# A change to a kernel

A Trainium2 kernel in raw Bass for eight cores. Each change is traced through the code before it is run; then its result is given, and at the end why.

## The inputs

From the reference program:

~~~python
kernel_name = 'mk_prb_d1_jaxref_1024_896dfb'
def setup_inputs(seed: int = 0):
    np.random.seed(seed)
    _w = jnp.asarray
    def _L0_attn_setup():
        import jax, jax.numpy as jnp
        import numpy as np
        D_MODEL = 1024
        B, S = (4, 4096)
        def _linear_scan(x_scan, a):
            def combine(l, r):
                al, xl = l
                ar, xr = r
                return (al * ar, ar * xl + xr)
            _, h = jax.lax.associative_scan(combine, (a, x_scan), axis=1)
            return h
        key = jax.random.key(seed)
        ks = jax.random.split(key, 4)
        scale = 1.0 / np.sqrt(D_MODEL)
        return {'x': jax.random.normal(ks[0], (B, S, D_MODEL), dtype=jnp.float32), 'Wg': jax.random.normal(ks[1], (D_MODEL, D_MODEL), dtype=jnp.float32) * scale, 'bg': jnp.zeros((D_MODEL,), dtype=jnp.float32), 'Wv': jax.random.normal(ks[2], (D_MODEL, D_MODEL), dtype=jnp.float32) * scale, 'bv': jnp.zeros((D_MODEL,), dtype=jnp.float32), 'Wd': jax.random.normal(ks[3], (D_MODEL, D_MODEL), dtype=jnp.float32) * scale, 'bd': jnp.ones((D_MODEL,), dtype=jnp.float32)}
    _L0_attn_in = _L0_attn_setup()
    def _L0_ffn_setup():
        import jax, jax.numpy as jnp
        import numpy as np
        HIDDEN = 1024
        INNER = 4096
        def _weight_quant(w):
            scale = 1.0 / jnp.clip(jnp.mean(jnp.abs(w)), 1e-05)
            wq = jnp.clip(jnp.round(w * scale), -1.0, 1.0) / scale
            return w + jax.lax.stop_gradient(wq - w)
        def _act_quant(x):
            scale = 127.0 / jnp.clip(jnp.max(jnp.abs(x), axis=-1, keepdims=True), 1e-05)
            xq = jnp.clip(jnp.round(x * scale), -128.0, 127.0) / scale
            return x + jax.lax.stop_gradient(xq - x)
        def _bitlinear(x, w):
            return jnp.einsum('bsi,oi->bso', _act_quant(x), _weight_quant(w))
        key = jax.random.key(seed)
        k0, k1, k2, k3 = jax.random.split(key, 4)
        x = jax.random.normal(k0, (4, 2048, HIDDEN), dtype=jnp.float32)
        w_gate = jax.random.normal(k1, (INNER, HIDDEN), dtype=jnp.float32) / np.sqrt(HIDDEN)
        w_up = jax.random.normal(k2, (INNER, HIDDEN), dtype=jnp.float32) / np.sqrt(HIDDEN)
        w_down = jax.random.normal(k3, (HIDDEN, INNER), dtype=jnp.float32) / np.sqrt(INNER)
        return {'x': x, 'w_gate': w_gate, 'w_up': w_up, 'w_down': w_down}
    _L0_ffn_in = _L0_ffn_setup()
    _d = {
        "L0_attn_x": _L0_attn_in["x"],
        "L0_attn_Wg": _L0_attn_in["Wg"],
        "L0_attn_bg": _L0_attn_in["bg"],
        "L0_attn_Wv": _L0_attn_in["Wv"],
        "L0_attn_bv": _L0_attn_in["bv"],
        "L0_attn_Wd": _L0_attn_in["Wd"],
        "L0_attn_bd": _L0_attn_in["bd"],
        "L0_ffn_w_gate": _L0_ffn_in["w_gate"],
        "L0_ffn_w_up": _L0_ffn_in["w_up"],
        "L0_ffn_w_down": _L0_ffn_in["w_down"],
    }
    _x0 = _d["L0_attn_x"]
    _d["L0_attn_x"] = jax.random.normal(jax.random.fold_in(jax.random.key(seed), 1), (8, 4096, 1024), dtype=_x0.dtype)
    del _x0
    return _d
~~~

## The kernel

This version passes the check below.

~~~python
import numpy as np
import concourse.bass as bass
import concourse.mybir as mybir
from concourse.bass_utils import run_bass_kernel_spmd
from contextlib import ExitStack
F32 = mybir.dt.float32
BF16 = mybir.dt.bfloat16
FP8 = mybir.dt.float8e4
I32 = mybir.dt.int32
AF = mybir.ActivationFunctionType
OP = mybir.AluOpType
AX = mybir.AxisListType
MAGIC = 12582912.0
RSQRT_SEED = 1597463007.0
T_TOK = 4096
D = 1024
INNER = 4096
TB = 512
NB = T_TOK // TB
NT = T_TOK // 128
EPS = 1e-5
SB0 = 16512
A0 = SB0
B0 = A0 + 32768
C0 = B0 + 32768
D0 = C0 + 32768
E0 = D0 + 65536
class Sem:
    def __init__(self, name):
        self.name = name
        self.h = None
        self.n = 0
class Line:
    def __init__(self, sem):
        self.sem = sem
        self.code = []
        self.passed = {}
    def need(self, toks):
        for tok in toks:
            if tok is None:
                continue
            sem, val = tok
            if self.passed.get(sem.name, 0) < val:
                self.passed[sem.name] = val
                self.code.append(lambda e, _s=sem, _v=val: e.wait_ge(_s.h, _v))
    def do(self, build, *toks):
        self.need(toks)
        sem = self.sem
        sem.n += 1
        self.code.append(lambda e, _b=build, _s=sem: _b(e).then_inc(_s.h, 1))
        return (sem, sem.n)
    def plain(self, build, *toks):
        self.need(toks)
        self.code.append(lambda e, _b=build: _b(e))
    def dma(self, sem, build, *toks):
        self.need(toks)
        sem.n += 16
        self.code.append(lambda e, _b=build, _s=sem: _b(e).then_inc(_s.h, 16))
        return (sem, sem.n)
    def run(self, e):
        for f in self.code:
            f(e)
def build_program():
    nc = bass.Bass("TRN2", target_bir_lowering=False)
    d_x = nc.dram_tensor("x", [T_TOK, D], F32, kind="ExternalInput").ap()
    d_xT = nc.dram_tensor("xT", [NB, 8, 128, TB], F32, kind="ExternalInput").ap()
    d_wa = nc.dram_tensor("wattn", [24, 128, 1024], F32, kind="ExternalInput").ap()
    d_w = [nc.dram_tensor(n, [16, 128, 2048], F32, kind="ExternalInput").ap()
           for n in ("wgate", "wup", "wdown")]
    d_bias = nc.dram_tensor("biasT", [128, 24], F32, kind="ExternalInput").ap()
    d_cst = nc.dram_tensor("consts", [128, 4], F32, kind="ExternalInput").ap()
    d_idf = nc.dram_tensor("identf", [128, 128], F32, kind="ExternalInput").ap()
    d_ones = nc.dram_tensor("ones", [128, 128], F32, kind="ExternalInput").ap()
    d_out = nc.dram_tensor("out", [NB, 8, 128, TB], F32, kind="ExternalOutput").ap()
    d_hT = nc.dram_tensor("scr_hT", [NB, 8, 128, TB], F32, kind="Internal").ap()
    es = ExitStack()
    def at(name, shape, dt, off):
        return nc.alloc_sbuf_tensor_at(name, shape, dt, offset=off)
    with es:
        Wq = [at("Wgq", [128, 16384 * 2], FP8, A0), at("Wuq", [128, 16384 * 2], FP8, B0),
              at("Wdq", [128, 16384 * 2], FP8, C0)]
        wa_stage = [at(f"wast{j}", [128, 1024], F32, C0 + j * 4096) for j in range(8)]
        wq_stage = [at(f"wqst{j}", [128, 2048], F32, C0 + j * 8192) for j in range(4)]
        wq_stage16 = [at(f"wqsh{j}", [128, 2048], BF16, C0 + j * 8192) for j in range(4)]
        wd_stage = [at(f"wdst{j}", [128, 2048], F32, D0 + 32768 + j * 8192) for j in range(4)]
        wd_stage16 = [at(f"wdsh{j}", [128, 2048], BF16, D0 + 32768 + j * 8192) for j in range(4)]
        Wa = at("Wa", [128, 24 * 1024], BF16, D0)
        xnT = [at(f"xnT{j}", [128, 8, TB], BF16, D0 + 49152 + j * 8192) for j in range(2)]
        qT = [at(f"qT{j}", [128, 32, TB], BF16, D0 + j * 32768) for j in range(2)]
        o = E0
        xs_off = [o, o + 4096]
        o += 8192
        tr = [at(f"tr{j}", [128, 1024], BF16, o + j * 2048) for j in range(3)]
        o += 6144
        xqT_off = o
        xqT = [at(f"xqT{j}", [128, 8, 128], BF16, o + j * 2048) for j in range(2)]
        o += 4096
        hx = [at(f"hx{j}", [128, TB], F32, o + j * 2048) for j in range(4)]
        xt = hx[2:4]
        o += 8192
        bc_off = o
        bc = at("bc", [128, TB], F32, o)
        o += 2048
        H_off = o
        H = at("H", [128, INNER], F32, o)
        o += 16384
        xin = [at("xin0", [128, D], F32, xs_off[0]), at("xin1", [128, D], F32, xs_off[1]),
               at("xin2", [128, D], F32, H_off + 8192), at("xin3", [128, D], F32, H_off + 12288)]
        sg = [at("sg0", [128, TB], F32, H_off), at("sg1", [128, TB], F32, H_off + 2048)]
        th = [at("th0", [128, TB], F32, H_off + 4096), at("th1", [128, TB], F32, xqT_off + 2048)]
        sd = [at("sd0", [128, TB], F32, H_off + 6144), at("sd1", [128, TB], F32, bc_off)]
        sm = {"o": o}
        def small(name, cols, dt=F32):
            t = at(name, [128, cols], dt, sm["o"])
            sm["o"] += -(-cols * 4 // 32) * 32
            return t
        idf = small("idf", 128)
        ones = small("ones_sb", 128)
        diag = small("diag", 128)
        bias = small("bias", 24)
        cst = small("cst", 4)
        carry = small("carry", 8)
        mv = at("mv", [128, NT, 2], F32, sm["o"])
        sm["o"] += NT * 8
        rstd = small("rstd", NT)
        bn = at("bn", [128, 4, 12], F32, sm["o"])
        sm["o"] += 192
        ve = small("ve", 4)
        n1 = small("n1", 4)
        n2 = small("n2", 4)
        acc = small("acc", 48)
        wsc = small("wsc", 24)
        dx = small("dx", 4)
        q_s = small("q_s", 16)
        dpall = small("dpall", NT)
        assert sm["o"] <= 229344, sm["o"]
        pb = [nc.alloc_psum_tensor(f"pb{j}", [128, 512], F32) for j in range(8)]
        sems = {}
        def sem(name):
            s = Sem(name)
            s.h = es.enter_context(nc.semaphore(name))
            sems[name] = s
            return s
        G = sem("G")
        pe, dve, act = Line(sem("PE_s")), Line(sem("DVE_s")), Line(sem("ACT_s"))
        sp, pool = Line(None), Line(None)
        XL = [sem(f"XL{j}") for j in range(4)]
        WL = [sem(f"WL{j}") for j in range(8)]
        UL = [sem(f"UL{j}") for j in range(4)]
        DL = [sem(f"DL{j}") for j in range(4)]
        TR = [sem(f"TR{j}") for j in range(3)]
        HS = [sem(f"HS{j}") for j in range(4)]
        HL = [sem(f"HL{j}") for j in range(2)]
        XT = [sem(f"XT{j}") for j in range(2)]
        OS = [sem(f"OS{j}") for j in range(2)]
        C_MAGIC = cst[:, 0:1]
        C_NMAGIC1 = cst[:, 1:2]
        for dst, src in ((cst, d_cst), (bias, d_bias), (idf, d_idf), (ones, d_ones)):
            pool.dma(G, lambda e, o=dst, i=src: e.dma_start(out=o[:], in_=i))
        consts_in = (G, G.n)
        ring = {"n": 0, "free": [None, None, None]}
        def turn(fill, out_ap, *out_free):
            j = ring["n"] % 3
            ring["n"] += 1
            full = fill(tr[j], ring["free"][j])
            tok = sp.dma(TR[j], lambda e, o=out_ap, i=tr[j]: e.dma_start_transpose(o, i[:]),
                         full, *out_free)
            ring["free"][j] = tok
            return tok
        x_free = [None] * 4
        x_full = {}
        xnT_full = {}
        xnT_free = {}
        def load_x(i, j):
            x_full[i] = sp.dma(XL[j], lambda e, o=xin[j], i_=d_x[i * 128:(i + 1) * 128, :]:
                               e.dma_start(out=o[:], in_=i_), x_free[j])
        bn_done = {}
        def stats(i, j):
            t = i % 4
            a = dve.do(lambda e, o=bn[:, t, 0:6], i_=xin[j][:, 0:512]: e.bn_stats(o, i_), x_full[i])
            b = dve.do(lambda e, o=bn[:, t, 6:12], i_=xin[j][:, 512:1024]: e.bn_stats(o, i_))
            bn_done[i] = dve.do(lambda e, o=mv[:, i, :], i_=bn[:, t, :]: e.bn_aggr(o, i_), a, b)
        rstd_done = {}
        def newton(b):
            var4 = mv[:, 4 * b:4 * b + 4, 1]
            y = rstd[:, 4 * b:4 * b + 4]
            yi = y.bitcast(I32)
            t = dve.do(lambda e: e.tensor_scalar(ve[:], var4, EPS, None, OP.add), bn_done[4 * b + 3])
            t = dve.do(lambda e: e.tensor_scalar(n1[:].bitcast(I32), ve[:].bitcast(I32), 1, None, OP.logical_shift_right), t)
            t = dve.do(lambda e: e.tensor_scalar(yi, n1[:].bitcast(I32), -1.0, RSQRT_SEED, OP.mult, OP.add), t)
            for _ in range(3):
                t = dve.do(lambda e: e.tensor_tensor(n1[:], y, y, OP.mult), t)
                t = dve.do(lambda e: e.scalar_tensor_tensor(n2[:], n1[:], -0.5, ve[:], OP.mult, OP.mult), t)
                t = dve.do(lambda e: e.scalar_tensor_tensor(y, n2[:], 1.5, y, OP.add, OP.mult), t)
            rstd_done[b] = t
        def norm(i, j):
            b, t = divmod(i, 4)
            def fill(tile, free):
                tok = dve.do(lambda e, o=tile, i_=xin[j], m=mv[:, i, 0:1], r=rstd[:, i:i + 1]:
                             e.tensor_scalar(o[:], i_[:], m, r, OP.subtract, OP.mult),
                             rstd_done[b], free)
                x_free[j] = tok
                return tok
            tok = turn(fill, xnT[b % 2][:, :, t * 128:(t + 1) * 128], xnT_free.get(b - 2))
            xnT_full.setdefault(b, []).append(tok)
        wa_full = {}
        wa_free = {}
        wa_cast = {}
        def load_wa(t):
            wa_full[t] = sp.dma(WL[t % 8], lambda e, o=wa_stage[t % 8], i_=d_wa[t]:
                                e.dma_start(out=o[:], in_=i_), wa_free.get(t - 8))
        def cast_wa(t):
            m, mat = divmod(t, 3)
            dst, src = Wa[:, t * 1024:(t + 1) * 1024], wa_stage[t % 8]
            if mat == 0 or (mat == 2 and m % 2):
                tok = act.do(lambda e: e.activation(dst, src[:], AF.Copy, bias=0.0, scale=1.0), wa_full[t])
            else:
                tok = dve.do(lambda e: e.tensor_copy(dst, src[:]), wa_full[t])
            wa_free[t] = tok
            wa_cast[t] = tok
        visits = [(0, 0, u) for u in range(16)] + [(1, 0, u) for u in range(16)]
        visits += [(0, 1, u) for u in range(16)] + [(1, 1, u) for u in range(16)]
        visits += [(2, 0, u) for u in range(16)]
        n_c = len(visits)
        visits += [(2, 1, u) for u in range(16)]
        v_full = {}
        v_done = {}
        sc_done = {}
        wq_done = {0: {}, 1: {}, 2: {}}
        abs_done = {}
        def stage_of(v):
            return (wq_stage[v % 4], wq_stage16[v % 4], UL[v % 4]) if v < n_c else \
                (wd_stage[v % 4], wd_stage16[v % 4], DL[v % 4])
        def load_visit(v, *toks):
            mat, _, u = visits[v]
            buf, _, s = stage_of(v)
            free = v_done.get(v - 4) if v != n_c and (v < n_c or v >= n_c + 4) else None
            v_full[v] = sp.dma(s, lambda e: e.dma_start(out=buf[:], in_=d_w[mat][u]), free, *toks)
        def visit(v):
            mat, second, u = visits[v]
            buf, half, _ = stage_of(v)
            c = 8 * mat
            if not second:
                tok = act.do(lambda e, a=acc[:, mat * 16 + u:mat * 16 + u + 1]:
                             e.activation(buf[:], buf[:], AF.Abs, bias=0.0, scale=1.0, accum_out=a), v_full[v])
                v_done[v] = tok
                abs_done[mat] = tok
                return
            dst = Wq[mat][:, u * 2048:(u + 1) * 2048]
            if u % 2 == 0:
                tok = dve.do(lambda e, s=wsc[:, c + 3:c + 4]:
                             e.tensor_scalar(dst, buf[:], s, None, OP.is_lt, saturate=False),
                             v_full[v], sc_done[mat])
                tok = dve.do(lambda e, s=wsc[:, c + 2:c + 3]:
                             e.scalar_tensor_tensor(dst, buf[:], s, dst, OP.is_gt, OP.subtract, saturate=False), tok)
            else:
                tok = act.do(lambda e, s=wsc[:, c:c + 1]:
                             e.activation(buf[:], buf[:], AF.Identity, bias=C_MAGIC, scale=s),
                             v_full[v], sc_done[mat])
                tok = act.do(lambda e: e.activation(half[:], buf[:], AF.Relu, bias=C_NMAGIC1, scale=1.0), tok)
                tok = dve.do(lambda e: e.tensor_scalar(dst, half[:], 2.0, -1.0, OP.min, OP.add, saturate=False), tok)
            v_done[v] = tok
            wq_done[mat][u] = tok
        misc_free = {"t": None}
        def mean_sum(mat):
            return dve.do(lambda e, o=wsc[:, 8 * mat + 5:8 * mat + 6], i=acc[:, mat * 16:mat * 16 + 16]:
                          e.tensor_reduce(o, i, AX.X, OP.add), abs_done[mat])
        def mean_bcast(mat, tok):
            return pe.do(lambda e, r=wsc[:, 8 * mat + 5:8 * mat + 6]:
                         e.matmul(pb[7][:, 0:1], ones[:], r, start=True, stop=True), tok, misc_free["t"])
        def mean_scales(mat, tok):
            c = 8 * mat
            col = [wsc[:, c + k:c + k + 1] for k in range(6)]
            t = dve.do(lambda e: e.tensor_scalar(col[4], pb[7][:, 0:1], 1.0 / (D * INNER), EPS, OP.mult, OP.max), tok)
            misc_free["t"] = t
            t = dve.do(lambda e: e.reciprocal(col[0], col[4]), t)
            t = dve.do(lambda e: e.reciprocal(col[1], col[0]), t)
            t = dve.do(lambda e: e.tensor_scalar(col[2], col[1], 0.5, None, OP.mult), t)
            sc_done[mat] = dve.do(lambda e: e.tensor_scalar(col[3], col[1], -0.5, None, OP.mult), t)
        xq_full = {}
        xq_scale = {}
        xqT_free = {}
        def ffn_x1(i):
            j = i % 2
            x = xin[j]
            s = [q_s[:, k:k + 1] for k in range(4)]
            t = dve.do(lambda e, m=mv[:, i, 0:1], r=rstd[:, i:i + 1]:
                       e.tensor_scalar(x[:], x[:], m, r, OP.subtract, OP.mult), x_full[i])
            t = dve.do(lambda e: e.tensor_reduce(s[0], x[:], AX.X, OP.max, apply_absolute_value=True), t)
            t = dve.do(lambda e: e.tensor_scalar(s[1], s[0], EPS, None, OP.max), t)
            t2 = dve.do(lambda e: e.reciprocal(s[2], s[1]), t)
            ts = dve.do(lambda e: e.tensor_scalar(s[3], s[2], 127.0, None, OP.mult), t2)
            xq_scale[i] = dve.do(lambda e, o=dx[:, 2 * j:2 * j + 1], w=wsc[:, 1:2]:
                                 e.tensor_scalar(o, s[1], 1.0 / 127.0, w, OP.mult, OP.mult),
                                 sc_done[0], silu_done.get(i - 2))
            xq_scale[i] = dve.do(lambda e, o=dx[:, 2 * j + 1:2 * j + 2], w=wsc[:, 9:10]:
                                 e.tensor_scalar(o, s[1], 1.0 / 127.0, w, OP.mult, OP.mult), sc_done[1])
            xq_round[i] = act.do(lambda e: e.activation(x[:], x[:], AF.Identity, bias=C_MAGIC, scale=s[3]), ts)
        xq_round = {}
        silu_done = {}
        def ffn_x2(i):
            j = i % 2
            def fill(tile, free):
                tok = dve.do(lambda e, o=tile: e.tensor_scalar(o[:], xin[j][:], -MAGIC, None, OP.add),
                             xq_round[i], free)
                x_free[j] = tok
                return tok
            xq_full[i] = turn(fill, xqT[j][:], xqT_free.get(i - 2) if i > 1 else scan_done.get(63))
        load_x_order = [(0, j) for j in range(4)]
        for i, j in load_x_order:
            load_x(j, j)
        n_wa = {"n": 0}
        def load_wa_to(n):
            while n_wa["n"] < min(n, 24):
                load_wa(n_wa["n"])
                n_wa["n"] += 1
        load_wa_to(8)
        dve.need([consts_in])
        act.need([consts_in])
        pe.need([consts_in])
        t0 = dve.do(lambda e: e.memset(carry[:], 0.0))
        carry_tok = [t0] * 8
        for j in range(4):
            stats(j, j)
        newton(0)
        for j in range(4):
            norm(j, j)
        for t in range(6):
            cast_wa(t)
        bank_free = [None] * 8
        h_free = [None] * 4
        h_stored = {}
        scan_done = {}
        step_rel = {}
        nv = {"load": 0, "done": 0}
        def loads_to(n):
            while nv["load"] < min(n, n_c):
                v = nv["load"]
                load_visit(v, *([wa_free[16 + 2 * v], wa_free[17 + 2 * v]] if v < 4 else []))
                nv["load"] += 1
        def visits_to(n):
            while nv["done"] < min(n, n_c):
                loads_to(nv["done"] + 1)
                visit(nv["done"])
                nv["done"] += 1
                loads_to(nv["done"] + 4)
        mean_tok = {}
        for b in range(NB):
            for m in range(8):
                s = 8 * b + m
                base = 3 * (s % 2)
                if b == 0:
                    load_wa_to(8 + 3 * (m + 1))
                if m == 0 and b + 1 < NB:
                    for j in range(4):
                        load_x(4 * (b + 1) + j, j)
                if b == NB - 1 and m == 0:
                    load_x(0, 0)
                    load_x(1, 1)
                toks = []
                for mat in range(3):
                    t = 3 * m + mat
                    bank = pb[base + mat]
                    pe.need([bank_free[base + mat]])
                    if m == 0 and mat == 0:
                        pe.need(xnT_full[b])
                    if b == 0:
                        pe.need([wa_cast[t]])
                    for k in range(8):
                        def mm(e, l=Wa[:, t * 1024 + k * 128:t * 1024 + (k + 1) * 128],
                               r=xnT[b % 2][:, k, :], o=bank[:], k=k):
                            return e.matmul(o, l, r, start=(k == 0), stop=(k == 7))
                        if k < 7:
                            pe.plain(mm)
                        else:
                            toks.append(pe.do(mm))
                if m == 7:
                    xnT_free[b] = toks[2]
                p = s % 2
                fr = scan_done.get(s - 2)
                a1 = act.do(lambda e, o=sg[p], i=pb[base], c=bias[:, m:m + 1]:
                            e.activation(o[:], i[:], AF.Sigmoid, bias=c, scale=1.0), toks[0], fr)
                a2 = act.do(lambda e, o=th[p], i=pb[base + 1], c=bias[:, 8 + m:9 + m]:
                            e.activation(o[:], i[:], AF.Tanh, bias=c, scale=1.0), toks[1])
                a3 = act.do(lambda e, o=sd[p], i=pb[base + 2], c=bias[:, 16 + m:17 + m]:
                            e.activation(o[:], i[:], AF.Sigmoid, bias=c, scale=1.0), toks[2])
                bank_free[base], bank_free[base + 1], bank_free[base + 2] = a1, a2, a3
                a4 = act.do(lambda e, o=sd[p]: e.activation(o[:], o[:], AF.Copy, bias=0.001, scale=0.998), a3)
                hj = s % 4
                d1 = dve.do(lambda e, o=sg[p], i=th[p]: e.tensor_tensor(o[:], o[:], i[:], OP.mult), a2)
                d2 = dve.do(lambda e, o=hx[hj], a=sd[p], i=sg[p], c=carry[:, m:m + 1]:
                            e.tensor_tensor_scan(o[:], a[:], i[:], c, OP.mult, OP.add),
                            a4, d1, h_free[hj], carry_tok[m])
                scan_done[s] = d2
                carry_tok[m] = dve.do(lambda e, o=carry[:, m:m + 1], i=hx[hj][:, TB - 1:TB]:
                                      e.tensor_copy(o, i), d2)
                h_free[hj] = h_stored[(b, m)] = sp.dma(
                    HS[hj], lambda e, o=d_hT[b, m], i=hx[hj]: e.dma_start(out=o, in_=i[:]), d2)
                h_free[hj] = h_stored[(b, m)]
                if b == 0 and m < 6:
                    for t in range(3 * (m + 2), 3 * (m + 3)):
                        cast_wa(t)
                if b + 1 < NB:
                    if 1 <= m <= 4:
                        stats(4 * (b + 1) + m - 1, m - 1)
                    if m == 5:
                        newton(b + 1)
                        norm(4 * (b + 1), 0)
                        norm(4 * (b + 1) + 1, 1)
                    if m == 6:
                        norm(4 * (b + 1) + 2, 2)
                        norm(4 * (b + 1) + 3, 3)
                if s == 7:
                    loads_to(4)
                if s >= 8:
                    visits_to((s - 7) * 64 // 54)
                for mat in (0, 1):
                    if mat in abs_done and mat not in mean_tok and nv["done"] >= 16 * (mat + 1):
                        mean_tok[mat] = [s, mean_sum(mat), None]
                    if mat in mean_tok and mat not in sc_done and s == mean_tok[mat][0] + 1:
                        mean_scales(mat, mean_bcast(mat, mean_tok[mat][1]))
                if s == 62:
                    ffn_x1(0)
                if s == 63:
                    ffn_x2(0)
        visits_to(64)
        attn_done = (pe.sem, pe.sem.n)
        h_w = {}
        q_done = {}
        stt_done = {}
        qT_full = {}
        down_done = {}
        ev_done = {}
        bc_tok = {"full": None, "free": None}
        dp_done = {}
        last_scan = scan_done[63]
        def quant_scales(i):
            s = [q_s[:, 4 + k:5 + k] for k in range(8)]
            t = dve.do(lambda e: e.tensor_reduce(s[2], H[:, 3072:4096], AX.X, OP.max, apply_absolute_value=True),
                       stt_done[(i, 7)])
            t = dve.do(lambda e: e.tensor_reduce(s[3], q_s[:, 4:7], AX.X, OP.max), t)
            t = dve.do(lambda e: e.tensor_scalar(s[4], s[3], EPS, None, OP.max), t)
            t2 = dve.do(lambda e: e.reciprocal(s[5], s[4]), t)
            t2 = dve.do(lambda e: e.tensor_scalar(s[6], s[5], 127.0, None, OP.mult), t2)
            dp_done[i] = dve.do(lambda e, o=dpall[:, i:i + 1], w=wsc[:, 17:18]:
                                e.tensor_scalar(o, s[4], 1.0 / 127.0, None, OP.mult), t)
            return t2
        def quant_round(i, pc, tok):
            hp = H[:, pc * 1024:(pc + 1) * 1024]
            q_done[(i, pc, 0)] = act.do(lambda e: e.activation(hp, hp, AF.Identity, bias=C_MAGIC, scale=q_s[:, 10:11]),
                                        tok)
        def quant_turn(i, pc):
            b, t = divmod(i, 4)
            hp = H[:, pc * 1024:(pc + 1) * 1024]
            def fill(tile, free):
                tok = dve.do(lambda e, o=tile: e.tensor_scalar(o[:], hp, -MAGIC, None, OP.add),
                             q_done[(i, pc, 0)], free)
                q_done[(i, pc, 1)] = tok
                return tok
            free = down_done.get((b - 2, 7)) if b >= 2 else (attn_done if b == 0 else v_done[n_c + 15])
            more = [v_done[n_c + k] for k in range(12, 16)] if b == 1 else []
            tok = turn(fill, qT[b % 2][:, pc * 8:(pc + 1) * 8, t * 128:(t + 1) * 128], free, *more)
            qT_full.setdefault(b, []).append(tok)
        def down_scale(i):
            t = dve.do(lambda e, c=dpall[:, i:i + 1], w=wsc[:, 17:18]:
                       e.tensor_scalar(diag[:], idf[:], c, w, OP.mult, OP.mult), dp_done[i], sc_done[2], misc_mm["t"])
            k = i % 4
            misc_mm["t"] = pe.do(lambda e, o=pb[7][:, k * 128:(k + 1) * 128]:
                                 e.matmul(o, ones[:], diag[:], start=True, stop=True), t, misc_free["t"])
            if k == 3:
                bc_tok["full"] = act.do(lambda e: e.activation(bc[:], pb[7][:], AF.Copy, bias=0.0, scale=1.0),
                                        misc_mm["t"], bc_tok["free"])
                misc_free["t"] = bc_tok["full"]
        misc_mm = {"t": None}
        gcount = {"load": 0, "done": 0}
        hx_full = {}
        hx_free = [h_stored[(7, 4)], h_stored[(7, 5)]]
        xt_free = [h_stored[(7, 6)], h_stored[(7, 7)]]
        def load_hx(g):
            b, m = divmod(g, 8)
            j = g % 2
            t1 = sp.dma(HL[j], lambda e: e.dma_start(out=hx[j][:], in_=d_hT[b, m]), hx_free[j], h_stored[(b, m)])
            t2 = sp.dma(XT[j], lambda e: e.dma_start(out=xt[j][:], in_=d_xT[b, m]), xt_free[j])
            hx_full[g] = (t1, t2)
        def down(g, bank):
            b, m = divmod(g, 8)
            j = g % 2
            pe.need([bank_free[bank]])
            if m == 0:
                pe.need(qT_full[b])
            if g < 8:
                pe.need([wq_done[2][2 * m], wq_done[2][2 * m + 1]])
            for c in range(32):
                def mm(e, l=Wq[2][:, (m * 32 + c) * 128:(m * 32 + c + 1) * 128], r=qT[b % 2][:, c, :],
                       o=pb[bank][:], c=c):
                    return e.matmul(o, l, r, start=(c == 0), stop=(c == 31))
                if c < 31:
                    pe.plain(mm)
                else:
                    down_done[(b, m)] = pe.do(mm)
            a = dve.do(lambda e: e.tensor_tensor(hx[j][:], hx[j][:], xt[j][:], OP.add), *hx_full[g])
            t = dve.do(lambda e: e.tensor_tensor(xt[j][:], pb[bank][:], bc[:], OP.mult),
                       down_done[(b, m)], bc_tok["full"], a)
            bank_free[bank] = t
            bc_tok["free"] = t
            t = dve.do(lambda e: e.tensor_tensor(hx[j][:], hx[j][:], xt[j][:], OP.add), t)
            xt_free[j] = t
            hx_free[j] = sp.dma(OS[j], lambda e: e.dma_start(out=d_out[b, m], in_=hx[j][:]), t)
            if g + 2 < 64:
                load_hx(g + 2)
        load_hx(0)
        load_hx(1)
        place = {}
        for g in range(64):
            b, m = divmod(g, 8)
            if b == 0:
                place[(5 * 8 + 1 + 3 * m)] = g
            elif b < 6:
                place[(4 * (b + 1) + m // 2) * 8 + 3 + 4 * (m % 2)] = g
            elif b == 6 and m < 6:
                place[(28 + m // 2) * 8 + 3 + 4 * (m % 2)] = g
        wv = {"load": n_c, "done": n_c}
        pair = 0
        qtok = None
        for i in range(NT):
            if i + 2 < NT:
                load_x(i + 2, i % 2)
            for s in range(8):
                sl = 8 * i + s
                pg, pu = 2 * (sl % 3), 2 * (sl % 3) + 1
                for mat, bank in ((0, pg), (1, pu)):
                    pe.need([bank_free[bank]])
                    if s == 0 and mat == 0:
                        pe.need([xq_full[i]])
                    if i == 0:
                        pe.need([wq_done[mat][2 * s], wq_done[mat][2 * s + 1]])
                    for k in range(8):
                        def mm(e, l=xqT[i % 2][:, k, :], r=Wq[mat][:, (s * 8 + k) * 512:(s * 8 + k + 1) * 512],
                               o=pb[bank][:], k=k):
                            return e.matmul(o, l, r, start=(k == 0), stop=(k == 7))
                        if k < 7:
                            pe.plain(mm)
                        else:
                            tok = pe.do(mm)
                    if mat == 0:
                        g_tok = tok
                    else:
                        u_tok = tok
                if s == 7:
                    xqT_free[i] = u_tok
                if i > 0 and s == 0:
                    quant_round(i - 1, 0, qtok)
                    quant_round(i - 1, 1, None)
                    quant_turn(i - 1, 0)
                    quant_turn(i - 1, 1)
                if i > 0 and s == 1:
                    quant_round(i - 1, 2, None)
                    quant_turn(i - 1, 2)
                if i > 0 and s == 2:
                    quant_round(i - 1, 3, None)
                    quant_turn(i - 1, 3)
                hs = H[:, s * 512:(s + 1) * 512]
                free = q_done[(i - 1, s // 2, 1)] if i > 0 else last_scan
                a = act.do(lambda e, o=hs, p=pb[pg], c=dx[:, 2 * (i % 2):2 * (i % 2) + 1]:
                           e.activation(o, p[:], AF.Silu, bias=0.0, scale=c), g_tok, free, xq_scale[i])
                bank_free[pg] = a
                if s == 7:
                    silu_done[i] = a
                t = dve.do(lambda e, o=hs, p=pb[pu], c=dx[:, 2 * (i % 2) + 1:2 * (i % 2) + 2]:
                           e.scalar_tensor_tensor(o, p[:], c, o, OP.mult, OP.mult), a, u_tok)
                bank_free[pu] = t
                stt_done[(i, s)] = t
                if s == 4:
                    dve.do(lambda e: e.tensor_reduce(q_s[:, 4:5], H[:, 0:2048], AX.X, OP.max,
                                                     apply_absolute_value=True), stt_done[(i, 3)])
                if s == 6:
                    dve.do(lambda e: e.tensor_reduce(q_s[:, 5:6], H[:, 2048:3072], AX.X, OP.max,
                                                     apply_absolute_value=True), stt_done[(i, 5)])
                if s == 7:
                    qtok = quant_scales(i)
                if i + 1 < NT and s == 2:
                    ffn_x1(i + 1)
                if i + 1 < NT and s == 3:
                    ffn_x2(i + 1)
                if i < 2:
                    visits_to(64 + sl + 1)
                if sl == 17:
                    mw = mean_sum(2)
                if sl == 18:
                    mean_scales(2, mean_bcast(2, mw))
                    for v in range(n_c, n_c + 4):
                        load_visit(v, attn_done)
                if 20 <= sl < 36:
                    v = n_c + sl - 20
                    visit(v)
                    if v + 4 < n_c + 16:
                        load_visit(v + 4)
                if i > 0 and i < 5 and s == 7 and i >= 4:
                    for k in range(4):
                        down_scale(k)
                if i >= 5 and s == 0:
                    pass
                if i >= 5 and s == 3:
                    down_scale(i - 1)
                if sl in place:
                    down(place[sl], 6)
        i = NT - 1
        quant_round(i, 0, qtok)
        for pc in range(1, 4):
            quant_round(i, pc, None)
        for pc in range(4):
            quant_turn(i, pc)
        down(54, 6)
        down(55, 0)
        down_scale(i)
        for m in range(8):
            down(56 + m, (1, 2, 3, 4, 5, 6, 0, 1)[m])
        for j in range(2):
            sp.need([(OS[j], OS[j].n)])
        block = es.enter_context(nc.Block())
        @block.sync
        def _(e):
            sp.run(e)
        @block.gpsimd
        def _(e):
            pool.run(e)
        @block.vector
        def _(e):
            dve.run(e)
        @block.scalar
        def _(e):
            act.run(e)
        @block.tensor
        def _(e):
            pe.run(e)
    return nc
_NC_CACHE = {}
def kernel(L0_attn_x, L0_attn_Wg, L0_attn_bg, L0_attn_Wv, L0_attn_bv,
           L0_attn_Wd, L0_attn_bd, L0_ffn_w_gate, L0_ffn_w_up, L0_ffn_w_down):
    f = np.float32
    x = np.ascontiguousarray(np.asarray(L0_attn_x, dtype=f))
    B = x.shape[0]
    wa = np.stack([np.asarray(w, f).reshape(8, 128, 8, 128) for w in (L0_attn_Wg, L0_attn_Wv, L0_attn_Wd)])
    wa = np.ascontiguousarray(wa.transpose(3, 0, 2, 1, 4)).reshape(24, 128, 1024)
    bias = np.concatenate([np.asarray(v, f).reshape(8, 128).T for v in (L0_attn_bg, L0_attn_bv, L0_attn_bd)], axis=1)
    def gate_up(w):
        w = np.asarray(w, f).reshape(8, 512, 2, 4, 128)
        return np.ascontiguousarray(w.transpose(0, 2, 4, 3, 1)).reshape(16, 128, 2048)
    wd = np.asarray(L0_ffn_w_down, f).reshape(8, 128, 2, 16, 128)
    wd = np.ascontiguousarray(wd.transpose(0, 2, 4, 3, 1)).reshape(16, 128, 2048)
    cst = np.zeros((128, 4), f)
    cst[:, 0] = MAGIC
    cst[:, 1] = -(MAGIC - 1.0)
    common = dict(wattn=wa, wgate=gate_up(L0_ffn_w_gate), wup=gate_up(L0_ffn_w_up), wdown=wd,
                  biasT=np.ascontiguousarray(bias), consts=cst, identf=np.eye(128, dtype=f),
                  ones=np.ones((128, 128), f))
    if "nc" not in _NC_CACHE:
        _NC_CACHE["nc"] = build_program()
    nc = _NC_CACHE["nc"]
    in_maps = []
    for b in range(B):
        xT = np.ascontiguousarray(x[b].reshape(NB, TB, 8, 128).transpose(0, 2, 3, 1))
        in_maps.append(dict(x=np.ascontiguousarray(x[b]), xT=xT, **common))
    res = run_bass_kernel_spmd(nc, in_maps, core_ids=list(range(B)))
    outs = [np.asarray(r["out"], f).transpose(0, 3, 1, 2).reshape(T_TOK, D) for r in res.results]
    return np.stack(outs, axis=0)
~~~

## The check

Each version is built for the chip and then run in the instruction-level simulator with its race detector on. The run must end, and the outputs must be finite and agree with the reference within bounds. A version can fail by a data race, a semaphore race, a deadlock, NaN or inf, wrong values, a read of memory that it has not written, or a refusal by the build. The simulator fills memory that was never written with NaN and refuses most reads of bytes that still belong to an earlier tile.

## Change 1, to the kernel above

~~~diff
--- before.py
+++ after.py
@@ -69,9 +69,9 @@
            for n in ("wgate", "wup", "wdown")]
     d_bias = nc.dram_tensor("biasT", [128, 24], F32, kind="ExternalInput").ap()
     d_cst = nc.dram_tensor("consts", [128, 4], F32, kind="ExternalInput").ap()
-    d_idf = nc.dram_tensor("identf", [128, 128], F32, kind="ExternalInput").ap()
     d_ones = nc.dram_tensor("ones", [128, 128], F32, kind="ExternalInput").ap()
     d_out = nc.dram_tensor("out", [NB, 8, 128, TB], F32, kind="ExternalOutput").ap()
+    d_dp = nc.dram_tensor("scr_dp", [NB, 4, 128], F32, kind="Internal").ap()
     d_hT = nc.dram_tensor("scr_hT", [NB, 8, 128, TB], F32, kind="Internal").ap()
     es = ExitStack()
     def at(name, shape, dt, off):
@@ -114,9 +114,8 @@
             t = at(name, [128, cols], dt, sm["o"])
             sm["o"] += -(-cols * 4 // 32) * 32
             return t
-        idf = small("idf", 128)
         ones = small("ones_sb", 128)
-        diag = small("diag", 128)
+        dps = small("dps", NT)
         bias = small("bias", 24)
         cst = small("cst", 4)
         carry = small("carry", 8)
@@ -153,10 +152,11 @@
         HL = [sem(f"HL{j}") for j in range(2)]
         XT = [sem(f"XT{j}") for j in range(2)]
         OS = [sem(f"OS{j}") for j in range(2)]
+        DP, BC = sem("DP"), sem("BC")
         C_MAGIC = cst[:, 0:1]
         C_NMAGIC1 = cst[:, 1:2]
-        for dst, src in ((cst, d_cst), (bias, d_bias), (idf, d_idf), (ones, d_ones)):
-            pool.dma(G, lambda e, o=dst, i=src: e.dma_start(out=o[:], in_=i))
+        for dst, src in ((cst, d_cst), (bias, d_bias), (ones, d_ones)):
+            act.dma(G, lambda e, o=dst, i=src: e.dma_start(out=o[:], in_=i))
         consts_in = (G, G.n)
         ring = {"n": 0, "free": [None, None, None]}
         def turn(fill, out_ap, *out_free):
@@ -315,7 +315,6 @@
                 load_wa(n_wa["n"])
                 n_wa["n"] += 1
         load_wa_to(8)
-        dve.need([consts_in])
         act.need([consts_in])
         pe.need([consts_in])
         t0 = dve.do(lambda e: e.memset(carry[:], 0.0))
@@ -351,12 +350,9 @@
                 base = 3 * (s % 2)
                 if b == 0:
                     load_wa_to(8 + 3 * (m + 1))
-                if m == 0 and b + 1 < NB:
+                if b == 0 and m == 1:
                     for j in range(4):
-                        load_x(4 * (b + 1) + j, j)
-                if b == NB - 1 and m == 0:
-                    load_x(0, 0)
-                    load_x(1, 1)
+                        load_x(4 + j, j)
                 toks = []
                 for mat in range(3):
                     t = 3 * m + mat
@@ -395,21 +391,26 @@
                 carry_tok[m] = dve.do(lambda e, o=carry[:, m:m + 1], i=hx[hj][:, TB - 1:TB]:
                                       e.tensor_copy(o, i), d2)
                 h_free[hj] = h_stored[(b, m)] = sp.dma(
-                    HS[hj], lambda e, o=d_hT[b, m], i=hx[hj]: e.dma_start(out=o, in_=i[:]), d2)
-                h_free[hj] = h_stored[(b, m)]
+                    HS[hj], lambda e, o=d_hT[b, m], i=hx[hj]: e.dma_start(out=o, in_=i[:]), carry_tok[m])
                 if b == 0 and m < 6:
                     for t in range(3 * (m + 2), 3 * (m + 3)):
                         cast_wa(t)
-                if b + 1 < NB:
-                    if 1 <= m <= 4:
-                        stats(4 * (b + 1) + m - 1, m - 1)
-                    if m == 5:
-                        newton(b + 1)
-                        norm(4 * (b + 1), 0)
-                        norm(4 * (b + 1) + 1, 1)
-                    if m == 6:
-                        norm(4 * (b + 1) + 2, 2)
-                        norm(4 * (b + 1) + 3, 3)
+                n, late = b + 1, 3 if b == 0 else 0
+                if n < NB:
+                    if m - late in (0, 1):
+                        for j in (2 * (m - late), 2 * (m - late) + 1):
+                            stats(4 * n + j, j)
+                    if m - late == 2:
+                        newton(n)
+                    if m - late in (2, 3):
+                        for j in (2 * (m - late) - 4, 2 * (m - late) - 3):
+                            norm(4 * n + j, j)
+                if m - late == 4 and b + 2 < NB:
+                    for j in range(4):
+                        load_x(4 * (b + 2) + j, j)
+                if m == 4 and b + 2 == NB:
+                    load_x(0, 0)
+                    load_x(1, 1)
                 if s == 7:
                     loads_to(4)
                 if s >= 8:
@@ -419,9 +420,9 @@
                         mean_tok[mat] = [s, mean_sum(mat), None]
                     if mat in mean_tok and mat not in sc_done and s == mean_tok[mat][0] + 1:
                         mean_scales(mat, mean_bcast(mat, mean_tok[mat][1]))
-                if s == 62:
+                if s == 58:
                     ffn_x1(0)
-                if s == 63:
+                if s == 59:
                     ffn_x2(0)
         visits_to(64)
         attn_done = (pe.sem, pe.sem.n)
@@ -461,17 +462,13 @@
             more = [v_done[n_c + k] for k in range(12, 16)] if b == 1 else []
             tok = turn(fill, qT[b % 2][:, pc * 8:(pc + 1) * 8, t * 128:(t + 1) * 128], free, *more)
             qT_full.setdefault(b, []).append(tok)
-        def down_scale(i):
-            t = dve.do(lambda e, c=dpall[:, i:i + 1], w=wsc[:, 17:18]:
-                       e.tensor_scalar(diag[:], idf[:], c, w, OP.mult, OP.mult), dp_done[i], sc_done[2], misc_mm["t"])
-            k = i % 4
-            misc_mm["t"] = pe.do(lambda e, o=pb[7][:, k * 128:(k + 1) * 128]:
-                                 e.matmul(o, ones[:], diag[:], start=True, stop=True), t, misc_free["t"])
-            if k == 3:
-                bc_tok["full"] = act.do(lambda e: e.activation(bc[:], pb[7][:], AF.Copy, bias=0.0, scale=1.0),
-                                        misc_mm["t"], bc_tok["free"])
-                misc_free["t"] = bc_tok["full"]
-        misc_mm = {"t": None}
+        def down_scale(b):
+            cols = slice(4 * b, 4 * b + 4)
+            t = dve.do(lambda e, w=wsc[:, 17:18]: e.tensor_scalar(dps[:, cols], dpall[:, cols], w, None, OP.mult),
+                       dp_done[4 * b + 3], sc_done[2])
+            t = sp.dma(DP, lambda e: e.dma_start(out=d_dp[b].rearrange("t p -> p t"), in_=dps[:, cols], allow_slow_non_contiguous=True), t)
+            row = d_dp[b].rearrange("(o t) p -> o (t p)", o=1).to_broadcast([128, TB])
+            bc_tok["full"] = sp.dma(BC, lambda e: e.dma_start(out=bc[:], in_=row), t, bc_tok["free"], last_scan)
         gcount = {"load": 0, "done": 0}
         hx_full = {}
         hx_free = [h_stored[(7, 4)], h_stored[(7, 5)]]
@@ -595,13 +592,10 @@
                     visit(v)
                     if v + 4 < n_c + 16:
                         load_visit(v + 4)
-                if i > 0 and i < 5 and s == 7 and i >= 4:
-                    for k in range(4):
-                        down_scale(k)
-                if i >= 5 and s == 0:
-                    pass
-                if i >= 5 and s == 3:
-                    down_scale(i - 1)
+                if i == 4 and s == 7:
+                    down_scale(0)
+                if i >= 8 and i % 4 == 0 and s == 0:
+                    down_scale(i // 4 - 1)
                 if sl in place:
                     down(place[sl], 6)
         i = NT - 1
@@ -612,7 +606,7 @@
             quant_turn(i, pc)
         down(54, 6)
         down(55, 0)
-        down_scale(i)
+        down_scale(NB - 1)
         for m in range(8):
             down(56 + m, (1, 2, 3, 4, 5, 6, 0, 1)[m])
         for j in range(2):
@@ -652,8 +646,7 @@
     cst[:, 0] = MAGIC
     cst[:, 1] = -(MAGIC - 1.0)
     common = dict(wattn=wa, wgate=gate_up(L0_ffn_w_gate), wup=gate_up(L0_ffn_w_up), wdown=wd,
-                  biasT=np.ascontiguousarray(bias), consts=cst, identf=np.eye(128, dtype=f),
-                  ones=np.ones((128, 128), f))
+                  biasT=np.ascontiguousarray(bias), consts=cst, ones=np.ones((128, 128), f))
     if "nc" not in _NC_CACHE:
         _NC_CACHE["nc"] = build_program()
     nc = _NC_CACHE["nc"]
~~~

### Trace

1. Hunks in order.
- `d_idf` removed; DRAM scratch `d_dp` [8,4,128] added.
- `idf`, `diag` removed; `dps` [128,32] added; the small area shrinks.
- Semaphores `DP`, `BC` added; three constant DMAs on `G` move from `pool` to `act`.
- `dve.need([consts_in])` removed.
- Block-1 x loads move to b=0, m=1.
- The `d_hT` store waits on `carry_tok[m]`; stats, newton, norm and x loads rescheduled; `load_x(0,0)`, `load_x(1,1)` move to b=6, m=4.
- `ffn_x1(0)` at s=58, `ffn_x2(0)` at s=59.
- `down_scale(b)` rewritten: DVE into `dps`, DMA to `d_dp[b]`, broadcast DMA into `bc`.
- New call sites: i=4 s=7; i=8,12,…,28 s=0; `down_scale(NB - 1)`.
- Host drops `identf`.

2. Constants. `G` reaches 48; `act.need` and `pe.need` wait for 48, the full count. Does DVE read `cst`, `bias` or `ones`? `C_MAGIC`, `C_NMAGIC1` and `bias` appear only in activations, `ones` only in the matmul. `idf` was DVE's sole constant and is gone, so the removed wait guarded nothing left.

3. x schedule. b=0, late=3: loads of tiles 4..7 at m=1 wait on `x_free[j]` from the prologue norms. Stats at m=3,4, newton(1) and norms 4,5 at m=5, norms 6,7 at m=6, loads 8..11 at m=7. For b≥1: stats at m=0,1, newton and norms at m=2, norms at m=3, next loads at m=4. At b=5, m=4 loads 28..31; at b=6 norms 28..31 at m=2,3; `b + 2 < NB` is false at m=4, and `load_x(0,0)`, `load_x(1,1)` wait on `x_free[0]`, `x_free[1]` from norms 28, 29. Each XL semaphore has one DMA in flight. The indices hold.

4. `xnT` reuse. norm of block n=b+1 writes `xnT[n % 2]` after `xnT_free.get(n - 2)`, set at b−1, m=7. For n=2 at b=1, m=2 this exists. No cycle: the token is an earlier PE matmul. `mv`, `bn`, `rstd` stay on DVE; `bn[:, t]` is rewritten after the newton chain has waited past the old `bn_aggr`.

5. Store on `carry_tok[m]`: later than `d2`, so strictly stronger; `h_free[hj]` now covers the carry copy's read of `hx[hj]` too.

6. `ffn_x1(0)` at s=58 needs `sc_done[0]` and `sc_done[1]`. `(s - 7) * 64 // 54` reaches 32 at s=34, so `mean_tok[1]` is set at 34 and `sc_done[1]` at 35; mat 0 at s=21/22. Both keys exist. `x_full[0]` is the reload from s=52. `xin[0]` at `xs_off[0]` aliases nothing else. `dx`, `q_s[0:4]` are first written here. This function closes.

7. `ffn_x2(0)` at s=59. Its transpose writes `xqT[0]`, guarded by `xqT_free.get(i - 2) if i > 1 else scan_done.get(63)`. At s=59 `scan_done` holds keys 0..59, so `.get(63)` gives None and the wait is dropped. What aliases the target? `xqT[0]` is [128,8,128] bf16, 2048 bytes at `xqT_off`. `th1` is at `xqT_off + 2048`, which is `xqT[1]`. `xqT[0]` covers bytes xqT_off..xqT_off+2047 and has no second name. The lost wait matters only for `xqT[1]`, written by `ffn_x2(1)` in the FFN loop at i=0, s=3, when `scan_done[63]` exists. The ring slot `tr[j]` still waits on `ring["free"][j]`. No overlap results.

8. SP order around s=59: the transpose waits on the DVE fill, which waits on `xq_round[0]` from ACT, issued at s=58 behind `ts` on DVE. All producers precede in program order on their queues, so no cycle forms. `load_x(2, 0)` at FFN i=0 waits on `x_free[0]` from this fill.

9. New `down_scale`, legality. `tensor_scalar(dps[:, cols], dpall[:, cols], w, None, mult)` has SBUF fp32 operands and a [128,1] scalar. The store writes `d_dp[b]` as [128,4] with a non-contiguous last dim on the DRAM side: 512 single-element descriptors, 32 per engine, far below 65,535, and the flag `allow_slow_non_contiguous=True` is given. The load reads [1,512] broadcast to [128,512]; the Trainium skill's page "DMA: Bandwidth & Descriptors" allows a repeated source, and the destination names each element once. How the builder treats `to_broadcast` is not printed.

10. Values. Old: `bc[p, k*128+q] = dpall[q, 4b+k] * w`. New: `d_dp[b][t][q] = dps[q, 4b+t]`, row index `t*128+q`. The contents match.

11. Writers before readers. `dp_done[i]` is set at s=7 of tile i. `down_scale(0)` at sl=39 needs `dp_done[3]` (sl=31) and `sc_done[2]` (sl=18). `down_scale(1)` at i=8 needs `dp_done[7]`; i=28 gives b=6 with `dp_done[27]`; the tail has `dp_done[31]`. Earlier columns 4b..4b+2 come from earlier DVE instructions, covered by the DVE semaphore count. `dps` and `d_dp` use distinct columns and rows per block, so no WAR arises. The broadcast waits on the DP token, as the same page requires for a DMA reading another's output.

12. `bc` lifetime. It aliases `sd1`, last read by scan 63 after `a4`; `last_scan` is waited. Block 0 downs sit at sl=41,44,…,62, all before `down_scale(1)` at sl=64, which waits on `bc_tok["free"]` from g=7. Block 1 downs run at sl=67..95, `down_scale(2)` at 96. Block 5 ends at sl=(24+3)*8+7=223, `down_scale(6)` at 224, block-6 downs m<6 at 227..247, then 54 and 55 in the tail before `down_scale(7)`. Each down reads `bc_tok["full"]` of its own block.

13. Semaphores `DP` and `BC`: could two DMAs be in flight on one? SP waits DP ≥ 16(b+1) before the broadcast, so the next DP store follows. The next BC DMA waits on `bc_tok["free"]`, a DVE op that itself followed the wait on the previous BC value. One in flight each.

14. Deadlock at sl=64: SP blocks on `dp_done`-chained DVE and on down(7)'s multiply. Those need `hx_full[7]` and `qT_full[0]`, issued earlier on SP. In the tail, down(55)'s output store is issued before the DP store. No cycle. Removed waits: `misc_mm`, and `misc_free` updates for `pb[7]`; `pb[7]` is now used only by `mean_bcast` and `mean_scales`, whose last use is sl=18 with `misc_free` intact.

15. `xin2`/`xin3` alias `H`, last read by norms 30, 31 at s=51, before scan 63; the first Silu waits on `last_scan`.

16. Weighing: no fault found. The riskiest access is the `xqT[0]` transpose that lost its `scan_done.get(63)` wait, closed by `th1` lying at `xqT_off + 2048`; next is the broadcast into `bc`, closed by `t, bc_tok["free"], last_scan`. A build refusal of the new DMA patterns is the residual risk. The forecast is a pass.

Verdict before the run: it passes the check (chance of passing: 77 in 100).

### Result

The version passed the check. It also gave the right result on a Trainium2 chip.

## Why change 1 passed

A near version failed with a data race:

~~~text
RaceCondition: Single-core race (core 0)
WRITE(hx3_83) without proper synchronization with prior op READ(hx3_83) which is DVE instruction #497, but this WRITE is only synchronized with DVE instructions through #496. The current op is SDMA packets on HWDGE queue of SP (qSPDynamicHW) engines 0,1,2,3,4,5,6,7,8,9,10,11,12,13,14,15 (#228 on engine 0).
Prior Instruction I-2427 : DVE TensorCopy out=[dt.float32@carry_100_set+7:[[8, 128], [1, 1]]] in=[dt.float32@hx3_83_set+511:[[512, 128], [1, 1]]]  update:S[DVE_s]++1
[cut]
~~~

From that version to this one:

~~~diff
--- before.py
+++ after.py
@@ -392,6 +392,5 @@
                                       e.tensor_copy(o, i), d2)
                 h_free[hj] = h_stored[(b, m)] = sp.dma(
-                    HS[hj], lambda e, o=d_hT[b, m], i=hx[hj]: e.dma_start(out=o, in_=i[:]), d2)
-                h_free[hj] = h_stored[(b, m)]
+                    HS[hj], lambda e, o=d_hT[b, m], i=hx[hj]: e.dma_start(out=o, in_=i[:]), carry_tok[m])
                 if b == 0 and m < 6:
                     for t in range(3 * (m + 2), 3 * (m + 3)):
~~~

The exposed place is the reuse of `hx[3]` as `xt[1]` after the scan phase. The message's prior instruction reads `hx3` at offset 511 into `carry` at offset 7. That is the copy `carry_tok[m]` for m=7, likely at s=63, where `hj` is 3. The writer, an SP DMA, is likely the `d_xT` load in `load_hx(1)`, whose own token is `xt_free[1] = h_stored[(7, 7)]`.

In the near version that store waited on `d2`, so SP was ordered after the scan (#496) but not after the copy (#497). The rule is in the Trainium skill, "Trainium Architecture — The Big Picture": engines are ordered only through semaphores. The message agrees.

The same `d2` wait stands in the original kernel. There `ffn_x2(0)` at `s == 63` protected it: its transpose made SP wait on a DVE fill issued after the copy, and `load_hx(1)` came later on SP. Moving the call to `s == 59` removed that cover.

Waiting on `carry_tok[m]` restores the order: copy, then store, then load. `hx[2]` was not exposed, because the s=63 store already waits past the s=62 copy.

No instruction reads the carry written at s=63, so the near version's outputs would likely have been right on a chip (not run).

The trace in hindsight. Step 5 holds the deciding fact, that the store on `carry_tok[m]` also covers the copy's read of `hx[hj]`. It treated this as a spare strengthening and never followed it to `xt_free` and `load_hx(1)`. Step 7 checked the dropped `scan_done.get(63)` wait against the `xqT[0]` bytes, but missed that the moved fill had also ordered SP after the s=63 copy. Step 16 therefore ranked the `xqT[0]` transpose first and did not name the `hx[3]` load. Step 9 rested on the unprinted handling of `to_broadcast`; the build and the right chip result settle that doubt, and step 16's doubt about a refusal.

To carry over. When a change moves a DMA with a semaphore wait earlier on an issuing queue, list the later DMAs of that queue that were ordered only by that wait. For each buffer they overwrite, check that its free token follows the last reader, including small copies such as a carry column.
